# A change to a kernel

A Trainium2 kernel in raw Bass for eight cores. Each change is traced through the code before it is run; then its result is given, and at the end why.

## The inputs

From the reference program:

~~~python
kernel_name = 'mk_prb_d1_jaxref_1024_b3e958'
def setup_inputs(seed: int = 0):
    np.random.seed(seed)
    _w = jnp.asarray
    def _L0_attn_setup():
        import jax, jax.numpy as jnp
        import numpy as np
        EMBED_DIM = 1024
        NUM_HEADS = 16
        HEAD_DIM = EMBED_DIM // NUM_HEADS
        key = jax.random.key(seed)
        k1, k2, k3 = jax.random.split(key, 3)
        B, S, E = (2, 2048, EMBED_DIM)
        x = jax.random.normal(k1, (B, S, E), dtype=jnp.float32)
        w_qkv = jax.random.normal(k2, (3 * E, E), dtype=jnp.float32) * (1.0 / np.sqrt(E))
        w_out = jax.random.normal(k3, (E, E), dtype=jnp.float32) * (1.0 / np.sqrt(E))
        return {'x': x, 'w_qkv': w_qkv, 'w_out': w_out}
    _L0_attn_in = _L0_attn_setup()
    def _L0_ffn_setup():
        import jax, jax.numpy as jnp
        import numpy as np
        B, S, D, H, E, K = (4, 2048, 1024, 4096, 4, 2)
        key = jax.random.key(seed)
        ks = jax.random.split(key, 7)
        s1 = 1.0 / np.sqrt(D)
        s2 = 1.0 / np.sqrt(H)
        return {'x': jax.random.normal(ks[0], (B, S, D), jnp.float32), 'w1': jax.random.uniform(ks[1], (E, D, H), jnp.float32, -s1, s1), 'b1': jax.random.uniform(ks[2], (E, H), jnp.float32, -s1, s1), 'w2': jax.random.uniform(ks[3], (E, H, D), jnp.float32, -s2, s2), 'b2': jax.random.uniform(ks[4], (E, D), jnp.float32, -s2, s2), 'wr': jax.random.uniform(ks[5], (D, E), jnp.float32, -s1, s1), 'br': jax.random.uniform(ks[6], (E,), jnp.float32, -s1, s1)}
    _L0_ffn_in = _L0_ffn_setup()
    _d = {
        "L0_attn_x": _L0_attn_in["x"],
        "L0_attn_w_qkv": _L0_attn_in["w_qkv"],
        "L0_attn_w_out": _L0_attn_in["w_out"],
        "L0_ffn_w1": _L0_ffn_in["w1"],
        "L0_ffn_b1": _L0_ffn_in["b1"],
        "L0_ffn_w2": _L0_ffn_in["w2"],
        "L0_ffn_b2": _L0_ffn_in["b2"],
        "L0_ffn_wr": _L0_ffn_in["wr"],
        "L0_ffn_br": _L0_ffn_in["br"],
    }
    _x0 = _d["L0_attn_x"]
    _d["L0_attn_x"] = jax.random.normal(jax.random.fold_in(jax.random.key(seed), 1), (8, 2048, 1024), dtype=_x0.dtype)
    del _x0
    return _d
~~~

## The kernel

This version passes the check below. Parts that the changes do not touch are left out, as marked.

~~~python
import contextlib
import numpy as np
import concourse.bass as bass
import concourse.mybir as mybir
from concourse.bass_utils import run_bass_kernel_spmd
F32 = mybir.dt.float32
BF16 = mybir.dt.bfloat16
I32 = mybir.dt.int32
AF = mybir.ActivationFunctionType
ALU = mybir.AluOpType
AX = mybir.AxisListType
S = 2048
D = 1024
NE = 4
HID = 4096
NTS = 16
NDC = 8
NPAIR = 8
# ... lines 19 to 21 left out
NQT = 8
STEPS = [(hp, qt, s) for hp in range(NPAIR) for qt in range(NQT) for s in range(qt + 1)]
N_ST = len(STEPS)
PER_PAIR = N_ST // NPAIR
def is_last(i):
    return STEPS[i][2] == STEPS[i][1]
def is_first(i):
    return STEPS[i][2] == 0
def blocks_of(i):
    hp, qt, s = STEPS[i]
    return (2 * s, 256), (2 * s + 1, 128 if s == qt else 256)
def step_cost(i):
    return 0.9 if is_last(i) else 1.0
LAST_N = np.cumsum([is_last(i) for i in range(N_ST)]).tolist()
LOG_PIECES = [(ts, k, half) for ts in range(NTS) for k in range(NE) for half in range(2)]
ROUTE = ("logits", "max", "cmp", "mask", "gate", "gate2")
LATE = ("cum", "slot", "high", "low", "B01", "B234", "A0", "A1", "A2", "A3")
# ... lines 39 to 41 left out
    return (9 * (i + 1)) // 10 >= len(LOG_PIECES)
N_LOG = min(i for i in range(N_ST) if last_logit(i)) + 1
STEP_GATE2 = N_LOG + 5
STEP_LATE = N_LOG + 14
def tile_groups():
    order = []
    for ts in range(NTS):
        order.append(("v", 0, ts))
        if ts % 4 == 3:
            order += [("k", 0, ts // 4), ("q", 0, ts // 4)]
# ... lines 52 to 58 stand in the diff
            if at[0] == 0:
                order.append(todo[0])
            at[0] += 1
            n, got = n - 1, got + 1
            if at[0] == size[todo[0][0]]:
                done.add(todo.pop(0))
                at[0] = 0
                end = True
        return got, end
    def until(key):
        got = 0
        while key not in done:
# ... lines 71 to 83 stand in the diff
                if hp < 4:
                    vs = [("v", 1, ts) for ts in range(4 * hp, 4 * hp + 4)]
# ... lines 86 to 92 stand in the diff
                h2, q2, s2 = STEPS[k]
# ... lines 94 to 100 stand in the diff
        if 2 * j >= STEP_LATE + len(LATE) and n_list < NE:
            todo.insert(1 if todo and at[0] else 0, ("list", n_list))
            n_list += 1
            pops -= 16
        if hp < NPAIR - 1:
            want = max(0, int(round(tot * min(1.0, cum / (0.97 * all_)))) - pops)
# ... lines 107 to 113 stand in the diff
        else:
# ... lines 115 to 136 stand in the diff
    out, pos = [], 0
    for g in ORDER[N_FRONT:]:
        pos += SIZE[g[0]]
# ... lines 140 to 145 stand in the diff
    wqk_h = nc.dram_tensor("wqk", [NPAIR, 128, 2048], F32, kind="ExternalInput")
    wv_h = nc.dram_tensor("wv", [2, 128, 4096], F32, kind="ExternalInput")
    wo_h = nc.dram_tensor("wo", [128, 8192], F32, kind="ExternalInput")
    w1_h = nc.dram_tensor("w1", [NE, D, HID], F32, kind="ExternalInput")
    b1_h = nc.dram_tensor("b1", [NE, HID], F32, kind="ExternalInput")
    w2_h = nc.dram_tensor("w2", [NE, HID, D], F32, kind="ExternalInput")
    b2_h = nc.dram_tensor("b2", [NE, D], F32, kind="ExternalInput")
    wr_h = nc.dram_tensor("wrt", [NE, D], F32, kind="ExternalInput")
    br_h = nc.dram_tensor("br", [NE], F32, kind="ExternalInput")
    y_h = nc.dram_tensor("y", [S, D], F32, kind="ExternalOutput")
    xn_h = nc.dram_tensor("xn_tm", [S, D], BF16, kind="Internal")
    crow_h = nc.dram_tensor("crow", [NE, D], F32, kind="Internal")
    y2 = y_h.ap().rearrange("n (h d) -> (n h) d", h=2)
# ... lines 159 to 162 left out
    def small(name, shape, dt=F32):
        size = 2 if dt == BF16 else 4
        for s in shape[1:]:
            size *= s
        t = at(name, shape, dt, top[0])
        top[0] += (size + 31) // 32 * 32
# ... lines 169 to 226 left out
    assert top[0] <= SMALL, top[0]
# ... lines 228 to 236 left out
    xn_fm = at("xn_fm", [128, NDC * S], BF16, o_xn)
    v_sb = at("v_sb", [128, NTS * 1536], BF16, o_v)
    q_sb = [at(f"q{i}", [128, S], BF16, o_qk + 8192 * i) for i in range(2)]
    k_sb = [at(f"k{i}", [128, S], BF16, o_qk + 4096 + 8192 * i) for i in range(2)]
    p_sb = [at(f"p{i}", [128, 1024], BF16, o_p + 2048 * i) for i in range(4)]
    nb = [at(f"nb{i}", [128, 1024], F32, o_p + 8192 + 4096 * i) for i in range(2)]
    rcp = at("rcp", [128, 512], F32, o_p + 16384)
    b1st = at("b1st", [32, 512], F32, o_p + 16384)
    cat = at("cat", [128, NPAIR * S], BF16, o_cat)
# ... lines 246 to 258 left out
    xt = [at(f"xt{t}", [128, 1024], F32, o) for t, o in
          enumerate([o_cat + 4096 * t for t in range(8)] + [o_p + 4096 * t for t in range(4)])]
    xnb = [at(f"xnb{i}", [128, 1024], BF16, (o_g if i < 4 else o_qk) + 2048 * i) for i in range(8)]
    xl = [at(f"xl{i}", [128, 1024], F32, o) for i, o in
          enumerate((o_g, o_g + 4096, o_cat + 24576, o_cat + 28672))]
    xr = [at(f"xr{i}", [128, 1024], F32, o) for i, o in enumerate((o_wp, o_wp + 4096, o_g, o_g + 4096))]
# ... lines 265 to 269 left out
    yh = at("yh", [128, 512], F32, o_v + 34816 + 12288)
    cp = at("cp", [128, 512], F32, o_p + 16384)
    w2b = [at(f"w2b{i}", [128, 4096], BF16, o_qk + 8192 * i) for i in range(4)]
    yacc = at("yacc", [128, NT * 1024], F32, o_cat)
    xg = [at("xg0", [128, 8 * XS], BF16, o_xg), at("xg1", [128, 8 * XS], BF16, o_wv)]
    xstA = [at(f"xstA{i}", [128, 1024], BF16, o_g + 2048 * i) for i in range(3)]
    xstB = [at(f"xstB{i}", [128, 1024], BF16, o_wv + 18432 + 2048 * i) for i in range(3)]
    assert o_xg + 18432 <= nc.sbuf_top - base, (o_xg + 18432, nc.sbuf_top - base)
    SC = [nc.alloc_psum_tensor(f"SC{i}", [128, 1024], F32) for i in range(3)]
# ... lines 279 to 285 stand in the diff
    def sem(name):
        return ctx.enter_context(nc.semaphore(name))
    s_con, s_b1, s_br, s_wr = sem("consts"), sem("b1"), sem("br"), sem("wr")
    s_x, s_xl = [sem(f"x{t}") for t in range(NXT)], [sem(f"xl{b}") for b in range(4)]
    s_wv, s_wq, s_wo = [sem("wv0"), sem("wv1")], [sem("wq0"), sem("wq1")], sem("wo")
    s_b1t, s_b1c = sem("b1_transposed"), sem("b1_copied")
    s_mv, s_r = sem("mean_var"), sem("rstd")
    s_xnb, s_xs, s_tin = sem("xnb_made"), [sem(f"xn_stored{b}") for b in range(8)], sem("xn_transposed")
    s_tea = sem("xn_evicted")
    s_g, s_gev, s_gea = sem("group_done"), sem("group_evicted_dve"), sem("group_evicted_act")
    s_lx = sem("logits_of_tile")
    s_qk, s_exp, s_msk, s_av = sem("scores"), sem("exp"), sem("masked"), sem("values")
    s_nb, s_ln, s_rcp, s_cat = sem("acc_copied"), sem("log_sum"), sem("inv_sum"), sem("cat_made")
    s_dif, s_ex, s_msk2, s_lists = sem("gate_dif"), sem("gate_exp"), sem("mask2_made"), sem("list_operands")
    s_idx, s_hp, s_hps, s_hidx = sem("idx_made"), sem("half_made"), sem("half_shifted"), sem("half_idx_made")
    s_xy, s_y0 = sem("x_in_y"), [sem(f"y0_{b}") for b in range(4)]
    s_ga, s_xg, s_xz = [sem(f"gathA{t}") for t in range(3)], sem("xgA_made"), sem("xg_zeroed")
# ... lines 303 to 309 left out
    def v_pair(half, ts):
        return bass.AP(v_sb, ts * 1536 + half * 768, [[NTS * 1536, 128], [192, 4], [128, 2], [1, 64]])
    class Stage:
        def __init__(self, slot0, chunks, half):
            self.slot0, self.chunks, self.half = slot0, chunks, half
            self.n = len(chunks)
            self.at = [sum(chunks[:k]) for k in range(self.n)]
            self.py = {}
            for step in range(8):
                for t in (["h"] if half else []) + list(range(NT)):
# ... lines 320 to 349 left out
    def sp_ffn(s, st):
        f = st.half
# ... lines 352 to 365 left out
    def sp_prog(s):
        for ts in range(NTS):
# ... lines 368 to 375 left out
        s.wait_ge(s_tin, NTS)
        for b in range(8):
            s.wait_ge(s_xs[b], 32)
        for ts in range(NTS):
# ... lines 380 to 382 left out
        for ts in range(NTS):
            s.wait_ge(s_av, N_LOG + 2 * ts)
            s.dma_start(y_h.ap()[ts * 128:(ts + 1) * 128, :], x_h.ap()[ts * 128:(ts + 1) * 128, :]).then_inc(s_xy, 16)
# ... lines 386 to 388 left out
        for t in range(9):
            s.wait_ge(s_ga[t % 3], 16 * (t // 3 + 1))
            sp_rows(s, 0, t, xstA[t % 3]).then_inc(s_xg, 16)
        s.wait_ge(s_xg, 16 * 9)
        s.wait_ge(s_av, N_ST)
# ... lines 394 to 398 left out
    def pool_wqk(g, hp):
        g.dma_start(wp[hp % 2][:], wqk_h.ap()[hp]).then_inc(s_wq[hp % 2], 16)
    def pool_wv(g, i):
        g.dma_start(wv[i][:], wv_h.ap()[i]).then_inc(s_wv[i], 16)
    def pool_w1(g, step, b):
        e_, u = divmod(step, 2)
        g.dma_start(w1b[b][:].rearrange("p (dc hh) -> p dc hh", hh=512),
                    w1_h.ap()[e_, :, u * 2048 + b * 512:u * 2048 + (b + 1) * 512]
                    .rearrange("(dc p) hh -> p dc hh", p=128)).then_inc(s_w1[b], 16)
    def pool_w2(g, step, b):
        e_, u = divmod(step, 2)
# ... lines 410 to 415 left out
    def pool_expert_rows(g, st, e_, ts):
        for t in ts:
            m = rows_before(st.half, e_) + t
# ... lines 419 to 421 left out
    def pool_scatter(g, q, src, sem_):
        g.indirect_dma_start(y_h.ap(), bass.IndirectOffsetOnAxis(idx_sb[:, q:q + 1], 0), src, None,
                             compute_op=ALU.add).then_inc(sem_, 16)
    def pool_const(g, e_, t):
        q = e_ * 16 + 8 + t
        if t == 0:
            g.indirect_dma_start(y_h.ap(), bass.IndirectOffsetOnAxis(uidx[:, q:q + 1], 0), cful[0:64, :],
                                 None, compute_op=ALU.add).then_inc(s_scc, 16)
        else:
            pool_scatter(g, q, cful[:], s_scc)
    def pool_ffn(g, st):
        f = st.half
# ... lines 434 to 440 left out
        for step in range(8):
            e_, u = divmod(step, 2)
# ... lines 443 to 446 left out
            if step < 7:
                for b in range(4):
                    g.wait_ge(s_h, H0[f] + (step * 16 + 4 * b + 4) * st.n)
                    pool_w1(g, step + 1, b)
                    if f and step == 0 and b == 0:
                        for k in range(4):
                            g.wait_ge(s_y0[k], 64)
# ... lines 454 to 460 left out
            if f:
                g.wait_ge(s_yhf, e_ + 1)
                g.indirect_dma_start(y2, bass.IndirectOffsetOnAxis(hidx[:, e_:e_ + 1], 0), yh[:], None,
                                     compute_op=ALU.add).then_inc(s_sch, 16)
            for t in range(NT):
                if t == 0:
                    g.wait_ge(s_yf, (0 if f else 4) + e_ + 1)
                else:
                    g.wait_ge(s_pye, PY0[f] + st.py[(step, t)] + 1)
                pool_scatter(g, st.tile_q(e_, t), yacc[:, t * 1024:(t + 1) * 1024], s_sc)
                if f:
                    pool_const(g, e_, t)
# ... lines 473 to 478 stand in the diff
        g.memset(ceps[:], 1e-5)
        g.memset(cneg8[:], -8.0)
        g.drain()
        g.affine_select(out=ident[:], in_=ident[:], compare_op=ALU.is_equal,
                        fill=0.0, base=0, pattern=[[-1, 128]], channel_multiplier=1)
        g.affine_select(out=identb[:], in_=identb[:], compare_op=ALU.is_equal,
                        fill=0.0, base=0, pattern=[[-1, 128]], channel_multiplier=1).then_inc(s_con)
        pool_wv(g, 0)
        pool_wqk(g, 0)
# ... lines 488 to 490 left out
        g.memset(bass.AP(v_sb, 64, [[NTS * 1536, 128], [192, NTS * NPAIR], [1, 64]]), 1.0)
# ... lines 492 to 513 left out
                        compare_op=ALU.is_gt, fill=0.0, base=0,
                        pattern=[[1, 4], [-1, 4]], channel_multiplier=0)
        g.affine_select(out=tri_bf[:], in_=tri_bf[:], compare_op=ALU.is_ge, fill=0.0,
                        base=0, pattern=[[1, 128]], channel_multiplier=-1).then_inc(s_con)
        for ts in range(NTS):
            if ts == 12:
                pool_wqk(g, 1)
                pool_wv(g, 1)
            g.wait_ge(s_xnb, ts + 1)
            g.dma_start(xn_h.ap()[ts * 128:(ts + 1) * 128, :], xnb[ts % 8][:]).then_inc(s_xs[ts % 8], 16)
# ... lines 524 to 529 stand in the diff
            if i == 6 * PER_PAIR:
                g.wait_ge(s_idx, 1)
                g.dma_start(wo[:], wo_h.ap()).then_inc(s_wo, 16)
            if hp == 6 and i % 12 == 0:
                if rows:
                    g.wait_ge(s_xg, 16 * rows)
# ... lines 536 to 554 stand in the diff
            pool_ffn(g, rest)
    cursor = [0, 0]
    def pe_group_mm(t, n):
        while n > 0:
            place, dc = cursor
# ... lines 560 to 568 stand in the diff
                if kind in "kq":
                    hp, tt = gr[1:]
                    t.wait_ge(s_wq[hp % 2], 16 * (hp // 2 + 1))
                    t.wait_ge(s_tea, 4 * tt + 4)
                if kind == "v":
                    half, ts = gr[1:]
                    t.wait_ge(s_wv[half], 16)
                    t.wait_ge(s_tea, ts + 1)
                if kind == "o":
                    t.wait_ge(s_wo, 16)
                    t.wait_ge(s_cat, 28 + gr[1] // 4 + 1)
                if kind == "rank":
                    t.wait_ge(s_msk2, 1)
                if kind == "list":
                    t.wait_ge(s_lists, gr[1] + 1)
            if kind == "rank":
                t.matmul(FB[0][:, 0:64], tri[:], mask2[:], start=True, stop=True)
                t.matmul(FB[0][:, 64:128], onesq[:], mask2[:], start=True, stop=True).then_inc(s_g)
            elif kind == "list":
                e_, ts = gr[1], dc
                m = t.matmul(FB[b][:, 0:80], amat[e_][:, ts * 128:(ts + 1) * 128],
                             bmat[:, (ts * 4 + e_) * 80:(ts * 4 + e_ + 1) * 80], start=(ts == 0), stop=(ts == NTS - 1))
                if ts == NTS - 1:
                    m.then_inc(s_g)
            else:
                if kind == "v":
                    half, ts = gr[1:]
                    lhs = xn_fm[:, dc * S + ts * 128:dc * S + (ts + 1) * 128]
                    rhs = wv[half][:, dc * 512:(dc + 1) * 512]
                elif kind == "o":
                    ts, half = gr[1:]
                    lhs = cat[:, dc * S + ts * 128:dc * S + (ts + 1) * 128]
                    rhs = wo[:, dc * 1024 + half * 512:dc * 1024 + (half + 1) * 512]
                else:
                    hp, tt = gr[1:]
# ... lines 604 to 610 stand in the diff
            if cursor[1] == SIZE[kind]:
                cursor[0], cursor[1] = place + 1, 0
            n -= 1
    def pe_xn(t, ts):
        tb = SC[ts % 2]
        t.wait_ge(s_xnb, ts + 1)
        if ts >= 2:
            t.wait_ge(s_tea, ts - 1)
        for dc in range(NDC):
            m = t.matmul(tb[:, dc * 128:(dc + 1) * 128], xnb[ts % 8][:, dc * 128:(dc + 1) * 128],
                         identb[:], start=True, stop=True)
        m.then_inc(s_tin)
    def pe_scores(t, i):
        hp, qt, s = STEPS[i]
        if i >= 3:
            t.wait_ge(s_exp, i - 2)
        elif i < 2:
            t.wait_ge(s_tea, NTS)
        if is_first(i) or s % 2 == 0:
            t.wait_ge(s_gev, max(EV_DVE[PLACE[("k", hp, (2 * s + 1) // 4)]], EV_DVE[PLACE[("q", hp, qt // 2)]]))
        for u, (kb, n) in enumerate(blocks_of(i)):
            for h in range(2):
                m = t.matmul(SC[i % 3][:, h * 512 + u * 256:h * 512 + u * 256 + n],
                             k_sb[hp % 2][h * 64:h * 64 + 64, kb * 128:(kb + 1) * 128],
                             q_sb[hp % 2][h * 64:h * 64 + 64, (qt + 1) * 256 - n:(qt + 1) * 256],
                             start=True, stop=True)
        m.then_inc(s_qk)
    def pe_values(t, i):
        hp, qt, s = STEPS[i]
        if is_last(i):
            t.wait_ge(s_msk, LAST_N[i])
        else:
            t.wait_ge(s_exp, i + 1)
        g = ("v", hp // 4, 2 * s + 1)
        if on_act(g):
            t.wait_ge(s_gea, EV_ACT[PLACE[g]])
        else:
            t.wait_ge(s_gev, EV_DVE[PLACE[g]])
        if i == 0:
            prev = max(p for p in range(N_FRONT) if BANK[ORDER[p]] == 1)
            t.wait_ge(s_gea if on_act(ORDER[prev]) else s_gev,
                      (EV_ACT if on_act(ORDER[prev]) else EV_DVE)[prev])
        elif is_first(i):
            t.wait_ge(s_nb, LAST_N[i - 1])
        for u, (kb, n) in enumerate(blocks_of(i)):
            for h in range(2):
                m = t.matmul(ACC[:, h * 256 + 256 - n:h * 256 + 256],
                             v_sb[:, kb * 1536 + hp * 192 + h * 64:kb * 1536 + hp * 192 + h * 64 + 128],
                             p_sb[i % 4][:, h * 512 + u * 256:h * 512 + u * 256 + n],
                             start=(kb == 0 and h == 0), stop=(kb == 2 * qt + 1 and h == 1))
        m.then_inc(s_av)
    def pe_ffn(t, st):
        f, n = st.half, st.n
        for step in range(8):
            e_, u = divmod(step, 2)
# ... lines 666 to 671 left out
                if f:
                    t.wait_ge(s_xz, e_ + 1)
            for hc in range(16):
                b = hc // 4
                if hc % 4 == 0:
                    t.wait_ge(s_w1[b], 16 * (W0[f] + step + 1))
                for k in range(n):
                    i = (step * 16 + hc) * n + k
                    if i >= 4:
                        t.wait_ge(s_gelu, H0[f] + i - 3)
# ... lines 682 to 688 stand in the diff
                    for dc in range(NDC):
                        m = t.matmul(bank[:, 0:st.chunks[k]],
                                     w1b[b][:, dc * 512 + (hc % 4) * 128:dc * 512 + (hc % 4 + 1) * 128],
                                     xg[e_ % 2][:, dc * XS + st.at[k]:dc * XS + st.at[k] + st.chunks[k]],
                                     start=(dc == 0), stop=(dc == NDC - 1))
                    m.then_inc(s_h)
            for tt in (["h"] if f else []) + list(range(NT)):
                i = st.py[(step, tt)]
                if PY0[f] + i >= 2:
                    t.wait_ge(s_pye, PY0[f] + i - 1)
                pt = PY[i % 2]
                for hc in range(16):
                    b = hc // 4
                    if i % (NT + f) == 0:
                        t.wait_ge(s_gelu, H0[f] + (step * 16 + hc + 1) * n)
                        if hc % 4 == 0:
                            t.wait_ge(s_w2[b], 16 * (W0[f] + step + 1))
                    for half in range(2):
                        w = w2b[b][:, (hc % 4) * 1024 + half * 512:(hc % 4) * 1024 + (half + 1) * 512]
                        if tt == "h":
                            m = t.matmul(pt[half * 64:half * 64 + 64, 0:512],
                                         h_sb[:, hc * CAP + 1024:hc * CAP + 1088], w,
                                         start=(hc == 0), stop=(hc == 15))
                        else:
                            m = t.matmul(pt[:, half * 512:(half + 1) * 512],
# ... lines 714 to 716 left out
    def pe_prog(t):
        t.wait_ge(s_con, 1)
        t.wait_ge(s_b1, 16)
        for e_ in range(NE):
            m = t.transpose(PC[0:128, e_ * 32:(e_ + 1) * 32], b1st[0:32, e_ * 128:(e_ + 1) * 128],
# ... lines 722 to 725 left out
        t.wait_ge(s_b1c, 1)
        for ts in range(NTS):
            pe_group_mm(t, 8)
            if ts % 4 == 3:
                pe_group_mm(t, 8)
            if ts + 2 < NTS:
                pe_xn(t, ts + 2)
            if ts % 4 == 3:
                pe_group_mm(t, 8)
# ... lines 735 to 750 stand in the diff
        t.wait_ge(s_pye, MAIN_PY)
        with t.If(t.value_load(nmxi[0:1, 0:1]) > CAP - 1):
            pe_ffn(t, rest)
# ... lines 754 to 761 stand in the diff
                     SC[ts % 2][:, 0:1024].rearrange("p (c t) -> p c t", t=128), AF.Identity).then_inc(s_tea)
    def act_rstd(a, ts):
        a.wait_ge(s_mv, ts + 1)
        a.activation(std_a[:, ts:ts + 1], mv3[:, ts:ts + 1, 1], AF.Ln, bias=ceps[:, 0:1])
        a.drain()
        a.activation(r_a[:, ts:ts + 1], std_a[:, ts:ts + 1], AF.Exp, scale=-0.5).then_inc(s_r)
    def act_exp(a, i):
        a.wait_ge(s_qk, i + 1)
        if i >= 4:
            a.wait_ge(s_av, i - 3)
        n = 384 if is_last(i) else 512
        a.activation(p_sb[i % 4][:].rearrange("p (h c) -> p h c", h=2)[:, :, 0:n],
                     SC[i % 3][:].rearrange("p (h c) -> p h c", h=2)[:, :, 0:n],
                     AF.Exp, bias=cneg8[:, 0:1], scale=0.125).then_inc(s_exp)
    def act_inverse(a, m):
        b = nb[m % 2]
        a.wait_ge(s_nb, 2 * m + 2)
        if m >= 1:
            a.wait_ge(s_cat, m)
        a.activation(rcp[0:64, :], b[64:128, 0:512], AF.Ln)
        a.activation(rcp[64:128, :], b[0:64, 512:1024], AF.Ln).then_inc(s_ln)
        a.wait_ge(s_ln, m + 1)
        a.activation(rcp[:], rcp[:], AF.Exp, scale=-1.0).then_inc(s_rcp)
    def act_ffn(a, st):
        f, n = st.half, st.n
        for step in range(8):
            e_, u = divmod(step, 2)
# ... lines 789 to 797 left out
    def act_prog(a):
        a.wait_ge(s_con, 1)
        a.wait_ge(s_b1t, 1)
        a.activation(b1_sb[:], PC[:, 0:128], AF.Identity).then_inc(s_b1c)
        for m in range(NTS + 4):
            if m < NTS:
                act_rstd(a, m)
            if 2 <= m < NTS + 2:
                act_xn_out(a, m - 2)
            if m >= 4:
                act_v_out(a, m - 4)
        act_exp(a, 0)
        for i in range(N_ST):
            if i + 1 < N_ST:
                act_exp(a, i + 1)
# ... lines 813 to 821 stand in the diff
            act_ffn(a, rest)
    lgt3 = lgt[:].rearrange("p (t k) -> p t k", k=4)
    l_e = bass.AP(lgt, 0, [[64, 128], [4, 16], [1, 4], [0, 4]])
    l_j = bass.AP(lgt, 0, [[64, 128], [4, 16], [0, 4], [1, 4]])
    cmpa4 = cmpa[:].rearrange("p (t e j) -> p t e j", e=4, j=4)
    cmpb4 = cmpb[:].rearrange("p (t e j) -> p t e j", e=4, j=4)
    def dve_logit(v, ts, k, half):
        if half == 0:
            v.drain()
        if (k, half) == (0, 0):
            v.wait_ge(s_xl[ts % 4], 16 * (ts // 4 + 1))
        m = v.scalar_tensor_tensor(
            junk[:, half * 512:(half + 1) * 512], xl[ts % 4][:, half * 512:(half + 1) * 512], mv[:, 2 * ts:2 * ts + 1],
            wr_bc[:, k * 1024 + half * 512:k * 1024 + (half + 1) * 512], ALU.subtract, ALU.mult,
            accum_out=lraw[:, half * 64 + ts * 4 + k:half * 64 + ts * 4 + k + 1])
        if (k, half) == (NE - 1, 1):
            m.then_inc(s_lx)
    def dve_route(v, what):
        v.drain()
        if what == "logits":
            v.tensor_tensor(lgt[:], lraw[:, 0:64], lraw[:, 64:128], ALU.add)
            v.drain()
            v.tensor_tensor(lgt3, lgt3, bass.AP(r_a, 0, [[16, 128], [1, 16], [0, 4]]), ALU.mult)
            v.drain()
            v.tensor_tensor(lgt3, lgt3, bass.AP(br_bc, 0, [[4, 128], [0, 16], [1, 4]]), ALU.add)
# ... lines 847 to 851 left out
        if what == "cmp":
# ... lines 853 to 855 left out
            v.tensor_tensor(cmpb4, cmpb4, bass.AP(lowt, 0, [[16, 128], [0, 16], [4, 4], [1, 4]]), ALU.mult)
            v.drain()
            v.tensor_tensor(cmpa[:], cmpa[:], cmpb[:], ALU.add)
        if what == "mask":
            v.tensor_reduce(cnt[:], cmpa[:].rearrange("p (q j) -> p q j", j=4), AX.X, ALU.add)
            v.drain()
            v.tensor_single_scalar(mask2[:], cnt[:], 1.5, ALU.is_le).then_inc(s_msk2)
        if what == "gate":
            v.wait_ge(s_ex, 1)
            v.tensor_tensor(g2a[:], exa[:], mask2[:], ALU.mult)
            v.drain()
            v.tensor_reduce(Sa[:], g2a[:].rearrange("p (t k) -> p t k", k=4), AX.X, ALU.add)
            v.drain()
            v.reciprocal(rSa[:], Sa[:])
        if what == "gate2":
            v.tensor_tensor(agate[:].rearrange("p (t k) -> p t k", k=4), g2a[:].rearrange("p (t k) -> p t k", k=4),
                            bass.AP(rSa, 0, [[16, 128], [1, 16], [0, 4]]), ALU.mult)
# ... lines 873 to 880 left out
        if what == "cum":
# ... lines 882 to 884 left out
            for lev in range(4):
# ... lines 886 to 888 left out
                v.tensor_tensor(dst[:, d:64], src[:, d:64], src[:, 0:64 - d], ALU.add)
                v.drain()
        if what == "slot":
# ... lines 892 to 895 left out
            v.tensor_tensor(spf[:], spf[:], cumB[:], ALU.add)
            v.drain()
            v.tensor_copy(nmxi[:], nmxf[:])
            v.tensor_tensor(unf[:].rearrange("p (ts k) -> p ts k", k=4), bass.AP(tid_f, 0, [[16, 128], [1, 16], [0, 4]]),
                            bass.AP(nef, 0, [[4, 128], [0, 16], [1, 4]]), ALU.add)
# ... lines 901 to 905 left out
            v.tensor_tensor(spf[:], spf[:], mask2[:], ALU.mult)
            v.drain()
            v.tensor_tensor(posf[:], spf[:], unf[:], ALU.add)
        scr3 = scr[:].rearrange("p (q k) -> p q k", k=16)
        if what == "high":
# ... lines 911 to 913 left out
            v.tensor_reduce(high[:], scr3, AX.X, ALU.add)
        if what == "low":
            v.scalar_tensor_tensor(low[:], high[:], -128.0, posf[:], ALU.mult, ALU.add)
# ... lines 917 to 919 left out
        if what == "B01":
            v.tensor_scalar_mul(b3[:, :, 0, :], scr3, tid_f[:, 0:1])
            v.tensor_tensor(bass.AP(bmat, 16, [[5120, 128], [320, 16], [80, 4], [1, 16]]),
                            scr[:].rearrange("p (t e k) -> p t e k", e=4, k=16),
                            bass.AP(iota16, 0, [[16, 128], [1, 16], [0, 4], [0, 16]]), ALU.mult)
        if what == "B234":
            for c, g in enumerate((g1, g2, g3)):
                v.tensor_tensor(b3[:, :, 2 + c, :], scr3, bass.AP(g, 0, [[64, 128], [1, 64], [0, 16]]), ALU.mult)
# ... lines 928 to 932 left out
    def dve_lists(v):
# ... lines 934 to 937 left out
        v.scalar_tensor_tensor(f3, l3[:, :, 1, :], 128.0, l3[:, :, 0, :], ALU.mult, ALU.add)
        v.tensor_tensor(g3d, l3[:, :, 2, :], l3[:, :, 3, :], ALU.add)
        v.drain()
        v.tensor_tensor(g3d, g3d, l3[:, :, 4, :], ALU.add)
        v.tensor_copy(idx_sb[:], idx_f[:]).then_inc(s_idx)
        v.drain()
        v.tensor_scalar(omg[:], gate_sb[:], -1.0, 1.0, ALU.mult, ALU.add)
        v.tensor_copy(hpf[0:64, 0:4], f3[0:64, :, 8])
        v.tensor_copy(hpf[0:64, 4:8], g3d[0:64, :, 8]).then_inc(s_hp)
    def dve_half_lists(v):
        g3d = gate_sb[:].rearrange("p (e k) -> p e k", e=NE)
        v.tensor_scalar(not63[:], last63[:], -1.0, 1.0, ALU.mult, ALU.add)
        v.wait_ge(s_hps, 32)
        v.drain()
        v.tensor_scalar(hidx[:], hpf[:, 0:4], 2.0, upper[:, 0:1], ALU.mult, ALU.add).then_inc(s_hidx)
        v.tensor_scalar(hgate[:], hpf[:, 4:8], last63[:, 0:1], not63[:, 0:1], ALU.mult, ALU.add)
        v.tensor_scalar(g3d[:, :, 8], g3d[:, :, 8], from63[:, 0:1], None, ALU.mult)
        v.drain()
        v.tensor_scalar(homg[:], hgate[:], -1.0, 1.0, ALU.mult, ALU.add)
    def dve_group_out(v, gr):
# ... lines 958 to 964 stand in the diff
            v.tensor_copy(dst[:, tt * 512:(tt + 1) * 512], bank).then_inc(s_gev)
        elif gr[0] == "v":
            half, ts = gr[1:]
# ... lines 968 to 974 stand in the diff
            v.tensor_copy(spf[:], FB[0][:, 0:64])
            v.tensor_copy(totf[:], FB[0][:, 64:128]).then_inc(s_gev)
        else:
            v.tensor_copy(lst[:, gr[1] * 80:(gr[1] + 1) * 80], bank[:, 0:80]).then_inc(s_gev)
            if PLACE[gr] == max(PLACE[("list", e_)] for e_ in range(NE)):
                dve_lists(v)
    def dve_mask(v, i):
        v.wait_ge(s_exp, i + 1)
        d = p_sb[i % 4][:].rearrange("p (b c) -> p b c", b=4)[:, :, 0:128]
        v.tensor_tensor(d, d, bass.AP(tri_bf, 0, [[128, 128], [0, 4], [1, 128]]), ALU.mult).then_inc(s_msk)
# ... lines 985 to 999 stand in the diff
        v.wait_ge(s_py, st.py[(step, "h")] + 1)
        if step == 0:
            for b in range(4):
                v.wait_ge(s_y0[b], 64)
        if u == 0:
            v.wait_ge(s_sch, 16 * e_)
            v.wait_ge(s_b2, 16 * (e_ + 1))
            for k in range(2):
                m = v.scalar_tensor_tensor(yh[64 * k:64 * k + 64, :], pt[64 * k:64 * k + 64, 0:512],
                                           hgate[64 * k:64 * k + 64, e_:e_ + 1],
                                           b2bc[64 * k:64 * k + 64, 512 * k:512 * k + 512], ALU.mult, ALU.add)
            m.then_inc(s_pye)
        else:
            v.scalar_tensor_tensor(yh[:], pt[:, 0:512], hgate[:, e_:e_ + 1], yh[:], ALU.mult, ALU.add).then_inc(s_pye)
# ... lines 1014 to 1019 left out
    def dve_const(v, e_):
        v.wait_ge(s_cbc, 16 * (e_ + 1))
        v.wait_ge(s_scc, 16 * 8 * e_)
        v.tensor_tensor(cful[:], cbc[:], b2bc[:], ALU.add).then_inc(s_cful)
        for k in range(2):
            m = v.scalar_tensor_tensor(yh[64 * k:64 * k + 64, :], cbc[64 * k:64 * k + 64, 512 * k:512 * k + 512],
                                       homg[64 * k:64 * k + 64, e_:e_ + 1], yh[64 * k:64 * k + 64, :],
                                       ALU.mult, ALU.add)
        m.then_inc(s_yhf)
    def dve_ffn(v, st):
        f = st.half
        for step in range(8):
            e_, u = divmod(step, 2)
            if f:
                dve_half(v, st, step)
            for t in range(NT):
# ... lines 1036 to 1040 left out
                if u == 1 and t > 0:
                    v.scalar_tensor_tensor(ya, cbc[:], c1, ya, ALU.mult, ALU.add)
                    v.drain()
                v.wait_ge(s_py, i + 1)
                if u == 0 and f:
                    if t == 0:
                        v.wait_ge(s_sc, 16 * e_ * NT)
                    v.scalar_tensor_tensor(ya, pt[:], gate_sb[:, q:q + 1], b2bc[:], ALU.mult, ALU.add).then_inc(s_pye)
                elif u == 0:
# ... lines 1050 to 1052 left out
                else:
                    v.scalar_tensor_tensor(ya, pt[:], gate_sb[:, q:q + 1], ya, ALU.mult, ALU.add).then_inc(s_pye)
                    if t == 0:
# ... lines 1056 to 1060 left out
                        v.scalar_tensor_tensor(ya, cbc[:], c1, ya, ALU.mult, ALU.add).then_inc(s_yf)
# ... lines 1062 to 1070 left out
    def dve_item(v, i):
        for piece in logits_at(i):
            dve_logit(v, *piece)
        if N_LOG <= i < N_LOG + 6:
            dve_route(v, ROUTE[i - N_LOG])
        if STEP_LATE <= i < STEP_LATE + len(LATE):
            dve_route(v, LATE[i - STEP_LATE])
    def dve_prog(v):
        front = ORDER[:N_FRONT]
        for m in range(NTS + 1):
            if m < NTS:
# ... lines 1082 to 1088 left out
            if m >= 1:
# ... lines 1090 to 1094 left out
                v.tensor_scalar(xnb[ts % 8][:], xt[ts % NXT][:], mv[:, 2 * ts:2 * ts + 1], r_a[:, ts:ts + 1],
                                ALU.subtract, ALU.mult).then_inc(s_xnb)
            if m >= 8 and m % 4 == 0:
                dve_group_out(v, ("k", 0, m // 4 - 2))
                dve_group_out(v, ("q", 0, m // 4 - 2))
        for tt in (3,):
            dve_group_out(v, ("k", 0, tt))
            dve_group_out(v, ("q", 0, tt))
        v.wait_ge(s_con, 2)
        v.tensor_copy(tid_f[:], tid_i[:])
        v.tensor_copy(iota128[:], i128[:])
        v.tensor_copy(iota16[:], i128[:, 0:16])
        v.tensor_scalar(thr16[:], i128[:, 0:16], 128.0, 128.0, ALU.mult, ALU.add)
# ... lines 1108 to 1145 stand in the diff
        dve_ffn(v, main)
        v.drain()
        with v.If(v.value_load(nmxi[0:1, 0:1]) > CAP - 1):
            v.tensor_scalar(omg[:], gate_sb[:], -1.0, None, ALU.mult)
            v.drain()
            dve_ffn(v, rest)
    with nc.Block() as blk:
        blk.sync(sp_prog)
        blk.gpsimd(pool_prog)
        blk.tensor(pe_prog)
# ... lines 1156 to 1185 left out
~~~

## The check

Each version is built for the chip and then run in the instruction-level simulator with its race detector on. The run must end, and the outputs must be finite and agree with the reference within bounds. A version can fail by a data race, a semaphore race, a deadlock, NaN or inf, wrong values, a read of memory that it has not written, or a refusal by the build. The simulator fills memory that was never written with NaN and refuses most reads of bytes that still belong to an earlier tile.

## Change 1, to the kernel above

~~~diff
--- before.py
+++ after.py
@@ -52,7 +52,7 @@
     n_front = len(order)
     size = {"k": 8, "q": 8, "v": 8, "o": 8, "rank": 1, "list": 16}
     todo, done, at = [], set(order), [0]
-    n_qk, n_a, n_b, n_c = [[0] * (N_ST // 2) for _ in range(4)]
+    n_qk, n_a, n_b, n_c = [[0] * (N_ST // 2 + 1) for _ in range(4)]
     def pull(n):
         got, end = 0, False
         while n > 0 and todo and not end:
@@ -71,13 +71,13 @@
             got += pull(1)[0]
         return got
     pops = n_list = 0
-    for j in range(N_ST // 2):
+    for j in range(N_ST // 2 + 1):
         i = 2 * j
-        hp, qt, s = STEPS[i]
+        hp = min(i // PER_PAIR, NPAIR - 1)
         if i % PER_PAIR == 0:
             while todo and hp > 0:
                 n_qk[j] += pull(1)[0]
-            if hp < NPAIR - 1:
+            if i < 7 * PER_PAIR:
                 a = []
                 for tt in range(4):
                     a += [("k", hp + 1, tt), ("q", hp + 1, tt)]
@@ -86,7 +86,7 @@
                     a = [x for pr in zip(a[0::2], a[1::2], vs) for x in pr]
                 todo += a
                 tot = 8 * len(a)
-            cum, all_ = 0.0, sum(step_cost(k) for k in range(i, i + PER_PAIR))
+            cum, all_ = 0.0, sum(step_cost(k) for k in range(i, min(i + PER_PAIR, N_ST)))
             pops = 0
         for k in (i + 2, i + 3):
             if k < N_ST:
@@ -94,7 +94,7 @@
                 m = until(("k", h2, (2 * s2 + 1) // 4)) + until(("q", h2, q2 // 2))
                 n_qk[j] += m
                 pops += m
-        cum += step_cost(i) + step_cost(i + 1)
+        cum += sum(step_cost(k) for k in (i, i + 1) if k < N_ST)
         if j == (N_LOG + 4) // 2 + 1:
             todo.insert(1 if todo and at[0] else 0, ("rank",))
             pops -= 1
@@ -107,7 +107,7 @@
         else:
             want = 8
         n_a[j], end = pull(min(2, want))
-        if not end or is_last(i):
+        if not end or (i >= 2 and is_last(i - 2)):
             n_b[j], end = pull(want - n_a[j])
             if not end:
                 n_c[j], end = pull(want - n_a[j] - n_b[j])
@@ -115,22 +115,27 @@
             n_c[j], end = pull(want - n_a[j])
         pops += n_a[j] + n_b[j] + n_c[j]
         for k in (i, i + 1):
-            for kb, _ in blocks_of(k):
-                assert ("v", hp // 4, kb) in done
-        for k in (i - 4, i - 3):
+            if k < N_ST:
+                assert all(("v", STEPS[k][0] // 4, kb) in done for kb, _ in blocks_of(k))
+        for k in (i - 6, i - 5):
             if hp == NPAIR - 1 and k >= 7 * PER_PAIR and is_last(k) and STEPS[k][1] % 2 == 1:
                 q = STEPS[k][1] // 2
                 todo += [("o", ts, half) for ts in range(4 * q, 4 * q + 4) for half in range(2)]
+    n_loop = len(order) + (1 if at[0] == 0 else 0)
     todo += [("o", ts, half) for ts in range(NTS) for half in range(2)
              if ("o", ts, half) not in done and ("o", ts, half) not in todo]
     while todo:
         pull(1)
-    return order, size, n_front, n_qk, n_a, n_b, n_c
-ORDER, SIZE, N_FRONT, N_QK, N_A, N_B, N_C = tile_groups()
+    return order, size, n_front, n_loop, n_qk, n_a, n_b, n_c
+ORDER, SIZE, N_FRONT, N_LOOP, N_QK, N_A, N_B, N_C = tile_groups()
 PLACE = {g: n for n, g in enumerate(ORDER)}
-BANK = {g: ((n + 1) % 2 if n < N_FRONT else 0) for n, g in enumerate(ORDER)}
+BANK = {g: (n + 1) % 2 if n < N_FRONT else 0 if n < N_LOOP else (2, 3, 4, 0)[(n - N_LOOP) % 4]
+        for n, g in enumerate(ORDER)}
 def on_act(g):
-    return g[0] == "v" and g[1] == 0
+    return g[0] == "v" and g[1] == 0 or g[0] == "o" and g[2] == 1 and PLACE[g] >= N_LOOP
+def before_in_bank(n):
+    same = [p for p in range(n) if BANK[ORDER[p]] == BANK[ORDER[n]]]
+    return same[-1] if same else -1
 EV_ACT = np.cumsum([on_act(g) for g in ORDER]).tolist()
 EV_DVE = np.cumsum([not on_act(g) for g in ORDER]).tolist()
 def finished(start, n):
@@ -140,6 +145,10 @@
         if start < pos <= start + n:
             out.append(g)
     return out, start + n
+def rows_done(j):
+    start = sum(N_QK[:j]) + sum(N_A[:j]) + sum(N_B[:j]) + sum(N_C[:j])
+    out, _ = finished(start, N_QK[j] + N_A[j] + N_B[j] + N_C[j])
+    return [g[1] for g in out if g[0] == "o" and g[2] == 1]
 def build_nc():
     nc = bass.Bass("TRN2", target_bir_lowering=False)
     x_h = nc.dram_tensor("x", [S, D], F32, kind="ExternalInput")
@@ -279,7 +288,7 @@
     PC = nc.alloc_psum_tensor("PC", [128, 512], F32)
     PF = nc.alloc_psum_tensor("PF", [128, 512], F32)
     ACC = PC
-    FB = [PF, PC]
+    FB = [PF[:], PC[:], SC[0][:, 0:512], SC[0][:, 512:1024], SC[1][:, 0:512]]
     PH = [SC[2][:, 0:512], SC[2][:, 512:1024], PC[:], PF[:]]
     PY = [SC[0][:], SC[1][:]]
     ctx = contextlib.ExitStack()
@@ -473,6 +482,19 @@
         g.wait_ge(s_sc, 16 * (32 if f else 64))
         g.wait_ge(s_scc, 16 * 32)
         g.wait_ge(s_sch, 16 * 4)
+    def pool_cat(g, m):
+        hp, q = divmod(m, 4)
+        g.wait_ge(s_rcp, m + 1)
+        o = hp * S + q * 512
+        g.tensor_tensor(cat[0:64, o:o + 512], nb[m % 2][0:64, 0:512], rcp[0:64, :], ALU.mult)
+        g.tensor_tensor(cat[64:128, o:o + 512], nb[m % 2][64:128, 512:1024], rcp[64:128, :], ALU.mult).then_inc(s_cat)
+        g.wait_ge(s_cat, m + 1)
+    def pool_add_y(g, ts):
+        for half in range(2):
+            gr = ("o", ts, half)
+            g.wait_ge(s_gea if on_act(gr) else s_gev, (EV_ACT if on_act(gr) else EV_DVE)[PLACE[gr]])
+        g.dma_start(y_h.ap()[ts * 128:(ts + 1) * 128, :], xr[ts % 4][:], accum_op=ALU.add
+                    ).then_inc(s_y0[ts % 4], 16)
     def pool_prog(g):
         g.memset(ident[:], 1.0)
         g.memset(identb[:], 1.0)
@@ -524,6 +546,8 @@
         rows = 0
         for i in range(N_ST):
             hp = STEPS[i][0]
+            if i >= 5 and is_last(i - 5) and STEPS[i - 5][1] % 2 == 1:
+                pool_cat(g, LAST_N[i - 5] // 2 - 1)
             if i % PER_PAIR == 0 and hp < NPAIR - 2:
                 g.wait_ge(s_g, PLACE[("q", hp, 3)] + 1)
                 pool_wqk(g, hp + 2)
@@ -536,19 +560,26 @@
                 for t in range(rows, rows + 3):
                     pool_gather(g, t, xstA[t % 3], s_ga[t % 3])
                 rows += 3
+                for k in range(3):
+                    g.wait_ge(s_ga[k], 16 * (rows // 3))
             if i == 7 * PER_PAIR:
                 g.wait_ge(s_g, PLACE[("q", 7, 3)] + 1)
                 for b in range(4):
                     pool_w1(g, 0, b)
-        g.wait_ge(s_xy, 16 * NTS)
-        for ts in range(NTS):
-            if ts == 12:
+                g.wait_ge(s_xy, 16 * NTS)
+            if i % 2 == 0 and i >= 7 * PER_PAIR + 2:
+                for ts in rows_done(i // 2 - 1):
+                    pool_add_y(g, ts)
+        for ts in rows_done(N_ST // 2 - 1):
+            pool_add_y(g, ts)
+        pool_cat(g, 31)
+        added = [ts for j in range(N_ST // 2) for ts in rows_done(j)]
+        for ts in range(len(added), NTS):
+            if ts == max(12, len(added)):
                 g.wait_ge(s_cat, 32)
                 for b in range(4):
                     pool_w2(g, 0, b)
-            g.wait_ge(s_gev, EV_DVE[PLACE[("o", ts, 1)]])
-            g.dma_start(y_h.ap()[ts * 128:(ts + 1) * 128, :], xr[ts % 4][:], accum_op=ALU.add
-                        ).then_inc(s_y0[ts % 4], 16)
+            pool_add_y(g, ts)
         g.wait_ge(s_hidx, 1)
         pool_ffn(g, main)
         with g.If(g.value_load(nmxi[0:1, 0:1]) > CAP - 1):
@@ -560,9 +591,7 @@
             gr = ORDER[place]
             kind, b = gr[0], BANK[gr]
             if dc == 0:
-                prev = place - 2 if place < N_FRONT else place - 1
-                if place == N_FRONT:
-                    prev = max(p for p in range(N_FRONT) if BANK[ORDER[p]] == 0)
+                prev = before_in_bank(place)
                 if prev >= 0:
                     t.wait_ge(s_gea if on_act(ORDER[prev]) else s_gev,
                               (EV_ACT if on_act(ORDER[prev]) else EV_DVE)[prev])
@@ -604,7 +633,7 @@
                     o = 0 if kind == "q" else 128
                     lhs = wp[hp % 2][:, dc * 256 + o:dc * 256 + o + 128]
                     rhs = xn_fm[:, dc * S + tt * 512:dc * S + (tt + 1) * 512]
-                m = t.matmul(FB[b][:], lhs, rhs, start=(dc == 0), stop=(dc == NDC - 1))
+                m = t.matmul(FB[b], lhs, rhs, start=(dc == 0), stop=(dc == NDC - 1))
                 if dc == NDC - 1:
                     m.then_inc(s_g)
             cursor[1] += 1
@@ -682,7 +711,9 @@
                     elif not f:
                         t.wait_ge(s_gelu, H0[f])
                     elif i == 3:
-                        t.wait_ge(s_gev, EV_DVE[-1])
+                        last = max(p for p in range(len(ORDER)) if BANK[ORDER[p]] == 0)
+                        t.wait_ge(s_gea if on_act(ORDER[last]) else s_gev,
+                                  (EV_ACT if on_act(ORDER[last]) else EV_DVE)[last])
                     elif i == 2:
                         t.wait_ge(s_nb, NPAIR * NQT)
                     bank = PH[i % 4]
@@ -735,16 +766,18 @@
         t.wait_ge(s_con, 2)
         pe_scores(t, 0)
         pe_scores(t, 1)
-        for j in range(N_ST // 2):
+        for j in range(N_ST // 2 + 1):
             i = 2 * j
             pe_group_mm(t, N_QK[j])
             if i + 2 < N_ST:
                 pe_scores(t, i + 2)
                 pe_scores(t, i + 3)
             pe_group_mm(t, N_A[j])
-            pe_values(t, i)
+            if j:
+                pe_values(t, i - 2)
             pe_group_mm(t, N_B[j])
-            pe_values(t, i + 1)
+            if j:
+                pe_values(t, i - 1)
             pe_group_mm(t, N_C[j])
         pe_group_mm(t, sum(SIZE[g[0]] for g in ORDER[cursor[0]:]) - cursor[1])
         pe_ffn(t, main)
@@ -754,8 +787,14 @@
     def act_v_out(a, ts):
         gr = ("v", 0, ts)
         a.wait_ge(s_g, PLACE[gr] + 1)
-        a.activation(v_pair(0, ts), FB[BANK[gr]][:].rearrange("p (a h c) -> p a h c", h=2, c=64),
+        a.activation(v_pair(0, ts), FB[BANK[gr]].rearrange("p (a h c) -> p a h c", h=2, c=64),
                      AF.Identity).then_inc(s_gea)
+    def act_o_out(a, gr):
+        ts = gr[1]
+        a.wait_ge(s_g, PLACE[gr] + 1)
+        if ts >= 4:
+            a.wait_ge(s_y0[ts % 4], 16 * (ts // 4))
+        a.activation(xr[ts % 4][:, 512:1024], FB[BANK[gr]], AF.Identity).then_inc(s_gea)
     def act_xn_out(a, ts):
         a.wait_ge(s_tin, ts + 1)
         a.activation(bass.AP(xn_fm, ts * 128, [[NDC * S, 128], [S, NDC], [1, 128]]),
@@ -813,9 +852,12 @@
             if i == N_LOG + 1:
                 a.wait_ge(s_dif, 1)
                 a.activation(exa[:], g2a[:], AF.Exp).then_inc(s_ex)
-            if i >= 2 and is_last(i - 2) and STEPS[i - 2][1] % 2 == 1:
-                act_inverse(a, LAST_N[i - 2] // 2 - 1)
+            if i >= 4 and is_last(i - 4) and STEPS[i - 4][1] % 2 == 1:
+                act_inverse(a, LAST_N[i - 4] // 2 - 1)
         act_inverse(a, 31)
+        for gr in ORDER[N_LOOP:]:
+            if on_act(gr):
+                act_o_out(a, gr)
         act_ffn(a, main)
         a.wait_ge(s_pye, MAIN_PY)
         with a.If(a.value_load(nmxi[0:1, 0:1]) > CAP - 1):
@@ -958,7 +1000,7 @@
         if on_act(gr):
             return
         v.wait_ge(s_g, PLACE[gr] + 1)
-        bank = FB[BANK[gr]][:]
+        bank = FB[BANK[gr]]
         if gr[0] in "kq":
             hp, tt = gr[1:]
             dst = (q_sb if gr[0] == "q" else k_sb)[hp % 2]
@@ -968,7 +1010,7 @@
             v.tensor_copy(v_pair(half, ts), bank.rearrange("p (a h c) -> p a h c", h=2, c=64)).then_inc(s_gev)
         elif gr[0] == "o":
             ts, half = gr[1:]
-            if half == 0 and ts >= 4:
+            if ts >= 4:
                 v.wait_ge(s_y0[ts % 4], 16 * (ts // 4))
             v.tensor_copy(xr[ts % 4][:, half * 512:(half + 1) * 512], bank).then_inc(s_gev)
         elif gr[0] == "rank":
@@ -985,15 +1027,11 @@
     def dve_acc(v, i):
         n = LAST_N[i] - 1
         m, half = divmod(n, 2)
+        if m >= 2:
+            v.wait_ge(s_cat, m - 1)
         v.wait_ge(s_av, i + 1)
         v.tensor_copy(bass.AP(nb[m % 2], half * 256, [[1024, 128], [512, 2], [1, 256]]),
                       ACC[:].rearrange("p (h c) -> p h c", h=2)).then_inc(s_nb)
-    def dve_cat(v, m):
-        hp, q = divmod(m, 4)
-        v.wait_ge(s_rcp, m + 1)
-        o = hp * S + q * 512
-        v.tensor_tensor(cat[0:64, o:o + 512], nb[m % 2][0:64, 0:512], rcp[0:64, :], ALU.mult)
-        v.tensor_tensor(cat[64:128, o:o + 512], nb[m % 2][64:128, 512:1024], rcp[64:128, :], ALU.mult).then_inc(s_cat)
     def dve_half(v, st, step):
         e_, u = divmod(step, 2)
         pt = PY[st.py[(step, "h")] % 2]
@@ -1108,38 +1146,36 @@
         v.wait_ge(s_wr, 16)
         v.wait_ge(s_br, 16)
         pos = 0
-        for j in range(N_ST // 2):
+        for j in range(N_ST // 2 + 1):
             i = 2 * j
             out, pos = finished(pos, N_QK[j])
             for gr in out:
                 dve_group_out(v, gr)
-            if is_last(i):
+            if i < N_ST and is_last(i):
                 dve_mask(v, i)
             out, pos = finished(pos, N_A[j])
             for gr in out:
                 dve_group_out(v, gr)
-            dve_item(v, i)
-            if is_last(i):
-                dve_acc(v, i)
-            if is_last(i + 1):
+            if i < N_ST:
+                dve_item(v, i)
+            if j and is_last(i - 2):
+                dve_acc(v, i - 2)
+            if i < N_ST and is_last(i + 1):
                 dve_mask(v, i + 1)
             out, pos = finished(pos, N_B[j])
             for gr in out:
                 dve_group_out(v, gr)
-            dve_item(v, i + 1)
-            if is_last(i + 1):
-                dve_acc(v, i + 1)
+            if i < N_ST:
+                dve_item(v, i + 1)
+            if j and is_last(i - 1):
+                dve_acc(v, i - 1)
             out, pos = finished(pos, N_C[j])
             for gr in out:
                 dve_group_out(v, gr)
-            for k in (i - 4, i - 3):
-                if k >= 0 and is_last(k) and STEPS[k][1] % 2 == 1:
-                    dve_cat(v, LAST_N[k] // 2 - 1)
             if i + 2 == 6 * PER_PAIR:
                 dve_half_lists(v)
             if i == 7 * PER_PAIR:
                 dve_zero(v, 0)
-        dve_cat(v, 31)
         out, pos = finished(pos, 10 ** 6)
         for gr in out:
             dve_group_out(v, gr)
~~~

### Trace

1. Inventory, in diff order.
- Schedule: the pair loop gets one more trip, j = 0..144, and `hp = min(i // PER_PAIR, NPAIR - 1)`. "o" groups are queued for k in (i-6, i-5). `n_loop` is new.
- `BANK`: groups from `N_LOOP` on rotate over (2, 3, 4, 0). `on_act` also takes "o" half 1 there. `before_in_bank` and `rows_done` are new.
- `FB` becomes five APs, with SC[0] and SC[1] halves added.
- Pool: `pool_cat` replaces `dve_cat`, and `pool_add_y` moves partly into the step loop. There are extra waits on `s_ga`, and the `s_xy` wait moves to i = 252.
- PE: `pe_values` runs one trip later. The PH wait for i = 3 is recomputed.
- ACT: `act_o_out` is new, and `act_inverse` is delayed to i-4.
- DVE: the "o" wait on `s_y0` now covers both halves, `dve_acc` waits on `s_cat`, and accs run one trip later.

2. p_sb and SC under the delay. Can exp i overwrite p_sb[i%4] early, or block PE? `if i >= 4: a.wait_ge(s_av, i - 3)` needs values i-4.
- At trip j, PE issues scores(i+2) (`s_exp` >= i), scores(i+3) (`s_exp` >= i+1), then values(i-2) and values(i-1).
- Exp i needs values i-4, which PE issued at trip j-1.
- For i = 4: scores 6 waits exp 3, and scores 7 waits exp 4, which needs values 0 (trip j = 1). There is no cycle, and the reuse is ordered by `s_av`.

3. nb, rcp and ACC.
- `dve_acc` for m writes nb[m%2]. Its last reader is `pool_cat(m-2)`, which brings `s_cat` to m-1, and the new wait asks `s_cat` >= m-1.
- `act_inverse(m)` waits `s_cat` >= m before rewriting rcp.
- `pe_values` on a first step waits `s_nb` >= LAST_N[i-1] before restarting ACC.
- Pool operands are SBUF only: nb, rcp and cat. GpSimd touches no PSUM. These lines hold.

4. Middle of the loop: pool against DVE. Pair-local odd-qt last steps are 2, 9, 20 and 35, so cats are issued at pool indices 7, 14, 25 and 40.
- Acc for m = 5 (step 41) needs `s_cat` >= 4, the cat of step 35, issued at pool index 40.
- Before it, pool index 36 waits on `s_g` for q(1,3), which PE produces by trip 18 without needing that cat. This does not close a cycle.

5. The "o" schedule in pair 7, which starts at i = 252 with todo empty. The steps with odd qt and last are 254, 261, 272 and 287.
- 254 is queued at i = 260 (j = 130, through i-6): ts 0..3.
- 261 is queued at i = 266 (j = 133, through i-5): ts 4..7.
- 272 is queued at i = 278 (j = 139): ts 8..11.
- 287 would need i = 292 and is never queued inside the loop.
- `want = 8` and each "o" group has size 8. `pull(2)` followed by `pull(6)` ends one group per trip.
- From j = 131 on: ts0 h0 at 131, ts0 h1 at 132, ts1 h1 at 134, ts2 h1 at 136, ts3 h1 at 138, ts4 h1 at 140, ts5 h1 at 142, and ts6 h0 at 143.

6. The added last trip, j = 144, i = 288. Does the pair-start branch run there? `if i % PER_PAIR == 0:` has 288 = 8*36, so it does. hp is 7, so `while todo and hp > 0: n_qk[j] += pull(1)[0]` empties todo.
- Todo holds ts6 h1, ts7 h0 and h1, and ts8..ts11 with both halves: 11 groups, N_QK[144] = 88.
- All of them stand in front of values(286) and values(287) on PE.
- On DVE they are evacuated before `dve_acc(v, i - 2)` and `dve_acc(v, i - 1)`.

7. DVE waits for those evacuations: `if ts >= 4: v.wait_ge(s_y0[ts % 4], 16 * (ts // 4))`.
- ts6 h1 needs y0[2] >= 16, from add 2.
- ts7 needs y0[3] >= 16, from add 3.
- ts8 needs y0[0] >= 32, from add 4.
- ts9 needs y0[1] >= 32, from add 5.
- ts10 h0 needs y0[2] >= 32, from add 6.
When does the pool issue add 6?

8. Pool issue points. Inside the loop the last even index is 286, which calls `rows_done(142)` = [5]. After the loop comes `rows_done(N_ST // 2 - 1)` = `rows_done(143)`. In trip 143 only ts6 h0 finished, so it is empty.
- Next is `pool_cat(g, 31)`, whose first line is `g.wait_ge(s_rcp, m + 1)`, so 32.
- `added` covers j = 0..143, giving 0..5. The remaining loop therefore starts at ts 6, behind `pool_cat(g, 31)`.

9. Who brings `s_rcp` to 32? Only `act_inverse(a, 31)`, which begins `a.wait_ge(s_nb, 2 * m + 2)` = 64. The 64th increment of `s_nb` is `dve_acc(287)`, since step 287 is the last last-step (LAST_N = 64).
- DVE reaches it only after the N_QK[144] list, ts10 h0 included. PE also orders values(287) behind those groups: the next bank 0 group waits `s_gev` of the previous one.
- The cycle: DVE at ts10 h0 waits for `s_y0[2]` = 32 from pool add 6. The pool sits in `pool_cat(31)` waiting for `s_rcp` = 32 from ACT. ACT waits for `s_nb` = 64 from DVE.

10. Could another increment release it? The printed `s_y0` increments come only from `pool_add_y`, four per semaphore. The later `wait_ge(s_y0[k], 64)` lines agree with exactly four times 16. An early fifth source is not in the printed lines.

11. Remaining places.
- `act_o_out` and the rotated banks come after the loop. SC[0] and SC[1] are used there after the scores, and `s_rcp`/`s_nb` precede them on ACT; the run does not reach them.
- xr[2] and xr[3] share o_g with the xstA staging. The deciding wait in `dve_zero` is left out.
- The `s_ga` waits in pair 6 close on the gathers just issued.

12. Weighing: the ring of step 9 follows from fixed program order on DVE, Pool and ACT and from exact counts, so it arises on every schedule. No earlier certain fault was found in the main loop. The run is forecast to stop near its end of attention, with DVE, Pool, ACT and then PE waiting for ever.

Verdict before the run: it deadlocks (chance of passing: 4 in 100).

### Result

The version deadlocked.

~~~text
DeadlockException: Deadlock detected!
simulate(): machine quiescent with 5 timeline(s) still parked — deadlock:
  Core 0: DVE waits for PL, PL waits for ACT, ACT waits for DVE.
  The program has branches, so an instruction said to be still to come may never run.
  Core 0: DVE is stuck at I-18118 (EventSemaphore, just before kernel.py:1015): y0_2 (Sem163) is 16 and must be >= 32. PL I-721 (DMACopy, kernel.py:496) would add 16, but comes 6 instructions after I-715, where PL is stuck; 2 more instructions would add to it.
  Core 0: PL is stuck at I-715 (EventSemaphore, just before kernel.py:489): inv_sum (Sem150) is 31 and must be >= 32. ACT I-19813 (Activation, kernel.py:823) would add 1, but comes 5 instructions after I-19808, where ACT is stuck.
  Core 0: ACT is stuck at I-19808 (EventSemaphore, just before kernel.py:820): acc_copied (Sem148) is 63 and must be >= 64. DVE I-18131 (TensorCopy, kernel.py:1033) would add 1, but comes 13 instructions after I-18118, where DVE is stuck.
  Core 0: PE is stuck at I-6334 (EventSemaphore, just before kernel.py:636): group_evicted_dve (Sem141) is 105 and must be >= 106. DVE I-18119 (TensorCopy, kernel.py:1015) would add 1, but comes 1 instruction after I-18118, where DVE is stuck; 7 more instructions would add to it.
  Core 0: SP is stuck at I-299 (EventSemaphore, just before kernel.py:351): values (Sem147) is 286 and must be >= 288. PE I-6372 (Matmult, kernel.py:686) would add 1, but comes 38 instructions after I-6334, where PE is stuck; 1 more instruction would add to it.
~~~

## Trying a fix

Steps 6 to 9 found this: at i = 288 the pair-start drain puts ts10 h0 before `dve_acc` 287. DVE holds `y0_2` at 16 of 32, Pool `inv_sum` at 31 of 32, ACT `acc_copied` at 63 of 64. The drain must skip the added trip.

~~~diff
--- before.py
+++ after.py
@@ -75,5 +75,5 @@
         i = 2 * j
         hp = min(i // PER_PAIR, NPAIR - 1)
-        if i % PER_PAIR == 0:
+        if i < N_ST and i % PER_PAIR == 0:
             while todo and hp > 0:
                 n_qk[j] += pull(1)[0]
~~~

Trip 144 now pulls only ts6 h1, whose wait on `s_y0[2]` needs 16, already supplied by add 2. Then `dve_acc` 287, `act_inverse` 31 and `pool_cat` 31 can run, and add 6 follows. The tail starts at ts7 h0. Its last bank 0 group is ts15 h0, so the PF wait also covers bank 3, while `s_gelu` covers the ACT evictions. The first-run tail and the left-out buffer waits remain the risk, yet a pass is more likely. Chance of passing: 77 in 100.

The patched version passed the check.

The passing run confirms that skipping the flush at i = 288 cures the fault, and that the tail over the rotated banks runs without a reported race; the patched version was not run on a chip. It adds no wait. Ten of the eleven groups now follow the last accumulator copy; the change's parts all stay. The forecast's cover of the banks before `PY` rests partly on left-out lines, such as the value of `st.half` in `main`.

## Why change 1 failed

The rule is in the code: each engine's program meets its waits in order, so work pulled in front of an accumulator copy must not wait for something that only this copy can release. Before the change no trip had i = 288, and `dve_cat(v, 31)` preceded DVE's remaining evictions. A chip would hang as well; the Trainium skill's page on debugging hangs names an unsatisfiable set of semaphore waits as a cause.

The trace in hindsight. Steps 5 to 9 decided it and hold, with step 6 finding the flush and step 9 closing the ring. The stops of DVE, Pool and ACT stand at the counts that the trace predicted; it gave no count for PE and did not name SP among the engines left waiting.

The first result bears out step 4 on the main loop: execution got through the values steps up to 285. Step 11 was open then. The patched version ran the rotated banks after the loop and the sharing of `xr[2]` and `xr[3]` with `xstA`, and the check reported no fault in either. The waits that order that sharing still stand partly on left-out lines.

To carry over. When a software-pipelined schedule gains a drain trip, evaluate every modulo test at the extra index, and check whether work it pulls forward waits on something that the drained work itself must release.
